# A change to a kernel

A Trainium2 kernel in raw Bass. Each change is traced through the code before it is run; then its result is given, and at the end why.

## The inputs

From the reference program:

~~~python
kernel_name = 'mk_perceiver_d4_seqx_r8_05fcd3'
~~~

The reference program's inputs, by name, type and shape:

~~~text
x: float32 [16, 64, 128]
ctx_1024: float32 [16, 1601, 128]
mask_BxS2_bk1: bool [16, 1601]
L0_xattn_Wq: float32 [128, 512]
L0_xattn_Wkv: float32 [128, 1024]
L0_xattn_Wo: float32 [512, 128]
L0_xattn_ln_x_g: float32 [128]
L0_xattn_ln_x_b: float32 [128]
L0_xattn_ln_l_g: float32 [128]
L0_xattn_ln_l_b: float32 [128]
L0_xattn_ln_o_g: float32 [128]
L0_xattn_ln_o_b: float32 [128]
L0_attn_Wq: float32 [64, 128]
L0_attn_Wk: float32 [64, 128]
L0_attn_Wv: float32 [128, 128]
L0_attn_Wog: float32 [128, 128]
L0_attn_Wi: float32 [8, 128]
L0_attn_bi: float32 [8]
L0_attn_Wf: float32 [8, 128]
L0_attn_bf: float32 [8]
L0_attn_ln_w: float32 [128]
L0_attn_ln_b: float32 [128]
L0_attn_Wout: float32 [128, 128]
L0_ffn_Wg: float32 [128, 8]
L0_ffn_W1: float32 [8, 128, 256]
L0_ffn_b1: float32 [8, 256]
L0_ffn_W2: float32 [8, 256, 128]
L0_ffn_b2: float32 [8, 128]
L1_xattn_W_q: float32 [128, 1024]
L1_xattn_W_k: float32 [128, 1024]
L1_xattn_W_v: float32 [128, 1024]
L1_xattn_W_o: float32 [1024, 128]
L1_xattn_b_o: float32 [128]
L1_attn_Wq: float32 [128, 128]
L1_attn_Wk: float32 [128, 128]
L1_attn_fc1_w: float32 [16, 1]
L1_attn_fc1_b: float32 [16]
L1_attn_fc2_w: float32 [128, 16]
L1_attn_fc2_b: float32 [128]
L1_ffn_w12: float32 [8, 512, 128]
L1_ffn_w3: float32 [8, 128, 256]
L1_ffn_gate_w: float32 [8, 128]
L2_xattn_Wq: float32 [128, 128]
L2_xattn_bq: float32 [128]
L2_xattn_Wk: float32 [128, 128]
L2_xattn_bk: float32 [128]
L2_xattn_Wv: float32 [128, 128]
L2_xattn_bv: float32 [128]
L2_attn_ln1_g: float32 [128]
L2_attn_ln1_b: float32 [128]
L2_attn_qkv_w: float32 [384, 128]
L2_attn_proj_w: float32 [128, 128]
L2_attn_proj_b: float32 [128]
L2_attn_pre_w: float32 [16, 16]
L2_attn_pre_b: float32 [16]
L2_attn_post_w: float32 [16, 16]
L2_attn_post_b: float32 [16]
L2_attn_ln2_g: float32 [128]
L2_attn_ln2_b: float32 [128]
L2_attn_fc1_w: float32 [512, 128]
L2_attn_fc1_b: float32 [512]
L2_attn_lnh_g: float32 [512]
L2_attn_lnh_b: float32 [512]
L2_attn_fc2_w: float32 [128, 512]
L2_attn_fc2_b: float32 [128]
L2_attn_gamma1: float32 [128]
L2_attn_gamma2: float32 [128]
L2_ffn_Wg: float32 [128, 8]
L2_ffn_bg: float32 [8]
L2_ffn_W1: float32 [8, 128, 512]
L2_ffn_b1: float32 [8, 512]
L2_ffn_W2: float32 [8, 512, 128]
L2_ffn_b2: float32 [8, 128]
L3_xattn_gamma_x: float32 [128]
L3_xattn_beta_x: float32 [128]
L3_xattn_gamma_l: float32 [128]
L3_xattn_beta_l: float32 [128]
L3_xattn_Wq: float32 [128, 512]
L3_xattn_Wkv: float32 [128, 1024]
L3_xattn_Wo: float32 [512, 128]
L3_attn_Wq_down: float32 [128, 1024]
L3_attn_Wk_down: float32 [128, 1024]
L3_attn_Wv_down: float32 [128, 1024]
L3_attn_Wq_up_c: float32 [64, 4]
L3_attn_Wq_up_e: float32 [64, 4]
L3_attn_Wk_up_c: float32 [64, 4]
L3_attn_Wk_up_e: float32 [64, 4]
L3_attn_Wv_up: float32 [64, 8]
L3_attn_Wc: float32 [128, 128]
L3_ffn_wf: float32 [128, 128]
L3_ffn_uf: float32 [128, 128]
L3_ffn_bf: float32 [128]
L3_ffn_wi: float32 [128, 128]
L3_ffn_ui: float32 [128, 128]
L3_ffn_bi: float32 [128]
L3_ffn_wc: float32 [128, 128]
L3_ffn_uc: float32 [128, 128]
L3_ffn_bc: float32 [128]
L3_ffn_wo: float32 [128, 128]
L3_ffn_uo: float32 [128, 128]
L3_ffn_bo: float32 [128]
L3_ffn_in_c: float32 [128]
~~~

## The kernel

This version passes the check below. Parts that the changes do not touch are left out, as marked.

~~~python
from contextlib import ExitStack
import numpy as np
import concourse.bass as bass
from concourse import mybir
ALU = mybir.AluOpType
ACT = mybir.ActivationFunctionType
AX = mybir.AxisListType.X
F32 = mybir.dt.float32
F32R = mybir.dt.float32r
BF16 = mybir.dt.bfloat16
U8 = mybir.dt.uint8
P = 128
# ... lines 13 to 16 left out
TOKENS = BATCHES * SEQ
# ... lines 18 to 53 left out
def over_tiles(ap, tiles):
    return ap.unsqueeze(1).to_broadcast([ap.shape[0], tiles, ap.shape[1]])
# ... lines 56 to 140 left out
def column_attention_stage(core, name, w, heads, scale, normed=False, first_loads=None):
    nc, lat = core.nc, core.lat
# ... lines 143 to 145 left out
    HALF = 8
# ... lines 147 to 157 left out
    WIDE = D + 1
# ... lines 159 to 193 left out
    with ExitStack() as ctx, ExitStack() as before_batches, ExitStack() as before_sums:
# ... lines 195 to 234 left out
        turned_bank, spare = s.ps("turned_bank", [P, BANK]), s.ps("spare", [P, BANK])
        first_banks = {("context", 0): spare[:], ("context", 3): turned_bank[:], ("queries", 0): acc[:, 0], ("queries", 1): acc[:, 1],
# ... lines 237 to 347 left out
        def _(pe):
            lane = Lane([spare], spare_full, spare_free)
# ... lines 350 to 365 left out
            def fill():
                if lane.count():
                    pe.wait_ge(spare_free, lane.count())
                return spare
# ... lines 370 to 466 left out
            def unit(u):
                for n, step in enumerate(STEPS):
# ... lines 469 to 492 left out
                    if job is None:
# ... lines 494 to 529 left out
                unit(u)
            pe.wait_ge(spare_free, lane.count())
# ... lines 532 to 537 stand in the diff
            if normed:
                normalize_act(nc, act, core.eps(EPS_5), TILES, stats, var_ready, std_ready, 1)
# ... lines 540 to 582 left out
            def take():
                act.wait_ge(spare_full, lane.count() + 1)
                lane.next()
                return spare
# ... lines 587 to 623 left out
            def unit(u):
                for n, step in enumerate(STEPS):
# ... lines 626 to 644 left out
                    if job is None:
# ... lines 646 to 707 left out
        def _(dve):
            lane, splits = Lane([spare], spare_full, spare_free), Lane([spare], spare_full, spare_free)
            if normed:
                normalize_twice_dve(nc, dve, y[:], lat[:], square[:], stats, var_ready, std_ready, 1)
            else:
                normalize_halves_dve(nc, dve, y[:], lat[:], square[:], stats, var_ready, std_ready, 0, y_ready)
# ... lines 714 to 730 left out
            def split_context(b, c):
                hi_rounded()
                emptied(split_chunk(b, c, spare))
            def split_queries(pair, q):
                hi_rounded()
                emptied(split_asked(pair, q, spare[:]))
# ... lines 737 to 770 left out
            def keep_sums(u):
                dve.wait_ge(sums_done, u + 1)
                sums = acc[:, :, 0:2 * WIDE].rearrange("p a (j d) -> p a j d", d=WIDE)
                nc.vector.reciprocal(rinv[:], sums[:, :, :, D])
                dve.drain()
                for a in range(2):
                    kept = nc.vector.tensor_tensor(mixed[:, 2 * a:2 * a + 2, :], sums[:, a, :, 0:D], over_last(rinv[:, a, :], D), ALU.mult)
# ... lines 778 to 802 left out
            def finish(job):
                if job[0] == "mixed":
                    dve.wait_ge(spare_full, lane.count() + 1)
                    of_g, of = job[1], job[2]
                    emptied(nc.vector.tensor_copy(mixedT[:, of // 2 % 2, HALF * of_g:HALF * (of_g + 1), of % 2, :],
                                                  spare[:].rearrange("p (h i) -> p h i", i=SEQ)))
# ... lines 809 to 827 left out
            def unit(u, job):
                for n, step in enumerate(STEPS):
# ... lines 830 to 833 left out
                    for k in step:
                        if u < UNITS:
                            see_tile(u, k)
                        if k == step.start and job is not None:
# ... lines 838 to 877 left out
            if normed:
# ... lines 879 to 886 left out
                nc.vector.tensor_tensor(lat[:], lat[:], y[:], ALU.add)
            else:
                nc.vector.tensor_tensor(lat[:], lat[:], turned, ALU.add)
def rotary_attention_stage(core, name, w, heads, scale):
    nc, lat = core.nc, core.lat
# ... lines 892 to 898 left out
    WIDE, OWN = KEYS + 2, SEQ + 2
# ... lines 900 to 906 left out
    HALF = KT // 2
# ... lines 908 to 911 left out
    BETWEEN = {0: {1: "queries"}, 1: {1: 0, 2: 1}, 2: {1: 2, 2: 3}, 3: {2: "output"}}
    PARTS = [[(q[0], len(q), P)] if q[-1] < CT - 1 else [(CT - 1, 1, TAIL), (CT, 1, OWN)] for q in QUADS]
    with ExitStack() as ctx, ExitStack() as before_batches:
# ... lines 915 to 942 left out
        score = s.ps("score", [P, 4 * BANK])
        bank_a = s.ps("bank_a", [P, BANK])
        bank_p = [s.ps(f"bank_p{i}", [P, BANK]) for i in range(2)]
        sums = s.ps("sums", [P, BANK])
# ... lines 947 to 957 left out
        first_banks = (bank_a, sums, score[:, 2 * BANK:3 * BANK], score[:, 3 * BANK:4 * BANK])
# ... lines 959 to 966 left out
        def lanes():
            return {"A": Lane([bank_a], a_full, a_free), "P": Lane(bank_p, projected_full, crossed_ready)}
# ... lines 969 to 1022 left out
        def _(pe):
# ... lines 1024 to 1059 left out
                filled("P", nc.tensor.matmul(bank, wk_hi[:, t, :], lo, start=False, stop=True))
            def scores(pair, parity, t, first=False):
# ... lines 1062 to 1066 left out
                for c, (c0, n) in enumerate(CHUNKS):
                    pe.wait_ge(keys_turned, NC * tile + c + 1)
                    mm = nc.tensor.matmul(score[:, c0:c0 + n], queries[:, pair % 2, parity, t * P:(t + 1) * P],
# ... lines 1070 to 1080 left out
            def sum_context(pair, parity, group, tiles, turned):
# ... lines 1082 to 1088 left out
                for k in tiles:
                    n = tile_of_keys[k][1]
                    mm = nc.tensor.matmul(sums[:, 0:GCOLS], rows[0:n, parity, k, :], probT[0:n, group, k, :],
# ... lines 1092 to 1101 left out
            def batch(pair, parity, first=False, last=False):
                before, after = preceding(pair, parity, 0)[0:2], following(pair, parity, R - 1)[0:2]
                turned = lane["A"].count()
                for t in range(R):
# ... lines 1106 to 1109 left out
                    for j in range(len(QUADS)):
                        sums, between = not (first and back), BETWEEN[t].get(j)
# ... lines 1112 to 1120 left out
                        if sums:
# ... lines 1122 to 1128 left out
                        elif between is not None and not last:
                            turn_context(*after, between)
                        if sums and behind:
# ... lines 1132 to 1146 left out
            def first_context(c):
# ... lines 1148 to 1152 left out
                for k in range(c0 // P, -(-(c0 + n) // P)):
                    size = tile_of_keys[k][1]
# ... lines 1155 to 1163 stand in the diff
                project(0, 0, 0, c)
            pe.wait_ge(w_loaded, LOADS)
# ... lines 1166 to 1185 left out
            pe.wait_ge(a_free, lane["A"].count())
            pe.wait_ge(exp_done, BATCHES * R)
# ... lines 1188 to 1193 stand in the diff
            normalize_act(nc, act, core.eps(EPS_5), TILES, stats, var_ready, std_ready, 1)
            normalize_act(nc, act, core.eps(EPS_5), TILES, stats, var_ready, std_ready, 2)
# ... lines 1196 to 1226 left out
            def exps(pair, parity, t):
                which = slice(t % 2, t % 2 + 1)
                act.wait_ge(peak_ready, tile_number(pair, parity, t) + 1)
                nc.scalar.activation(prob[:, t % 2, 0:KEYS], score[:, 0:KEYS], ACT.Exp, bias=neg_peak[:, which], scale=scale,
# ... lines 1231 to 1241 left out
            def keep_sums(pair, parity, group):
                act.wait_ge(sums_done, (pair * 2 + parity) * GROUPS + group + 1)
                nc.scalar.copy(mixed[:, group * 4:(group + 1) * 4, parity, :], sums[:, 0:GCOLS].rearrange("p (h i) -> p h i", i=SEQ))\
# ... lines 1245 to 1247 left out
            def batch(pair, parity, first=False, last=False):
                before, after = preceding(pair, parity, 0)[0:2], following(pair, parity, R - 1)[0:2]
                for t in range(R):
# ... lines 1251 to 1255 left out
                    for j in range(len(QUADS)):
# ... lines 1257 to 1273 left out
                        elif between is not None and not last:
# ... lines 1275 to 1297 left out
            keep_turned_act(nc, act, yT, (score[:, 0:BANK], score[:, BANK:2 * BANK]), y_turned, 1, yT_kept)
# ... lines 1299 to 1385 left out
        def _(dve):
# ... lines 1387 to 1400 left out
            def maximum(pair, parity, t):
                tile, which = tile_number(pair, parity, t), t % 2
                for h, (c0, n) in enumerate(HALVES):
                    dve.wait_ge(score_half, 2 * tile + h + 1)
                    nc.vector.tensor_reduce(peak[:, h:h + 1], score[:, c0:c0 + n], AX, ALU.max)
# ... lines 1406 to 1420 left out
            normalize_twice_dve(nc, dve, y[:], lat[:], square[:], stats, var_ready, std_ready, 1)
# ... lines 1422 to 1447 left out
            nc.vector.tensor_tensor(lat[:], lat[:], score[:, 0:TOKENS].rearrange("p (t d) -> p t d", d=D), ALU.add)
def single_head_stage(core, name, w, opening):
    nc, lat = core.nc, core.lat
# ... lines 1451 to 1458 left out
    with ExitStack() as ctx:
# ... lines 1460 to 1473 left out
        score = s.ps("score", [P, 4 * BANK])
        lane_bank = [s.ps(f"lane{i}", [P, BANK]) for i in range(3)]
        sums = s.ps("sums", [P, BANK])
# ... lines 1477 to 1489 left out
        first_banks = (score[:, 2 * BANK:3 * BANK], score[:, 3 * BANK:4 * BANK], sums[:])
        def lanes():
            return {"A": Lane(lane_bank[0:2], act_full, act_free), "D": Lane(lane_bank[2:3], dve_full, dve_free)}
# ... lines 1493 to 1511 left out
        def _(pe):
            lane = lanes()
            pe.wait_ge(w_loaded, opening.W_LOADS)
            for n, source in enumerate((wq, wk)):
                turn = nc.tensor.transpose(score[:, n * P:(n + 1) * P], source[:], core.ident[:])
# ... lines 1517 to 1531 left out
            turn_tiles_pe(nc, pe, core.ident[:], y[:], lane_bank[0:2], y_ready, 1, y_turned, by_halves=True)
            pe.wait_ge(w_kept, 1)
            nc.tensor.matmul(score[:, BANK:BANK + D], wT[:, 0, :], wT[:, 1, :], start=True, stop=True)
            nc.tensor.matmul(score[:, BANK + D:BANK + D + 1], wT[:, 1, :], bq[:], start=True, stop=True)\
# ... lines 1536 to 1563 left out
            def scores(pair, first=False):
                if not first:
                    pe.wait_ge(exp_done, pair)
                for c, (c0, n) in enumerate(CHUNKS):
                    for h in range(2):
                        mm = nc.tensor.matmul(score[h * SEQ:(h + 1) * SEQ, c0:c0 + n], queries[:, h * SEQ:(h + 1) * SEQ],
# ... lines 1570 to 1580 left out
            def sum_context(pair, parity, tiles, turned, first=False):
# ... lines 1582 to 1586 left out
                for k in tiles:
                    n = tile_of_keys[k][1]
                    for h in range(2):
                        mm = nc.tensor.matmul(sums[h * SEQ:(h + 1) * SEQ, 0:D], probT[0:n, k, h * SEQ:(h + 1) * SEQ],
# ... lines 1591 to 1618 left out
            turn_tiles_pe(nc, pe, core.ident[:], mixed[:], lane_bank[0:2], sums_kept, PAIRS, mixed_turned)
            pe.wait_ge(exp_done, PAIRS)
            pe.wait_ge(mixedT_kept, 2)
# ... lines 1622 to 1627 stand in the diff
            def keep_first(n):
                h, c = ALL_CTX[n]
# ... lines 1630 to 1637 left out
            nc.scalar.copy(wT[:].rearrange("p n d -> p (n d)"), score[:, 0:2 * P]).then_inc(w_kept, 1)
            for n in range(len(ALL_CTX) - 2, len(ALL_CTX)):
                keep_first(n)
            keep_turned_act(nc, act, yT, lane_bank[0:2], y_turned, 1, yT_kept)
            act.wait_ge(w_turned, 2)
            nc.scalar.copy(fold_qk[:], score[:, BANK:BANK + D])
            nc.scalar.copy(query_bias[:], score[:, BANK + D:BANK + D + 1]).then_inc(w_kept, 1)
# ... lines 1645 to 1657 left out
            def exps(pair):
                act.wait_ge(peak_ready, pair + 1)
                nc.scalar.activation(prob[:], score[:, 0:CTX], ACT.Exp, bias=neg_peak[:], scale=SCALE, accum_out=rsum[:])\
                    .then_inc(exp_done, 1)
            def keep_sums(pair):
                act.wait_ge(sums_done, pair + 1)
                nc.scalar.copy(mixed[:, bass.ds(pair, 1), :].rearrange("p a d -> p (a d)"), sums[:, 0:D]).then_inc(sums_kept, 1)
# ... lines 1665 to 1689 left out
            keep_turned_act(nc, act, mixedT, lane_bank[0:2], mixed_turned, 1, mixedT_kept)
# ... lines 1691 to 1715 left out
        def _(dve):
            lane = lanes()
            normalize_halves_dve(nc, dve, y[:], lat[:], square[:], stats, var_ready, std_ready, 0, y_ready)
# ... lines 1719 to 1729 left out
            def maximum(pair):
                for h, (c0, n) in enumerate(HALVES):
                    dve.wait_ge(score_half, 2 * pair + h + 1)
                    nc.vector.tensor_reduce(peak[:, h:h + 1], score[:, c0:c0 + n], AX, ALU.max)
# ... lines 1734 to 1762 left out
            nc.vector.tensor_tensor(lat[:], lat[:], over_tiles(bv_rows[:], TILES), ALU.add)
            dve.drain()
            dve.wait_ge(out_done, 1)
            nc.vector.tensor_tensor(lat[:], lat[:], score[:, 0:TOKENS].rearrange("p (t d) -> p t d", d=D), ALU.add)
def top2_mask_dve(nc, dve, prob, rank, low, mask, work):
# ... lines 1768 to 1770 left out
    for source, chosen in ((prob, first), (rest, mask)):
# ... lines 1772 to 1781 left out
        if chosen is first:
# ... lines 1783 to 1786 left out
def moe_stage(core, name, kind, wg, w1, b1, w2, b2, bg=None, load_next=None):
    nc, lat = core.nc, core.lat
    E = 8
    swiglu = kind == "swiglu"
    H = w2.shape[2] if swiglu else w1.shape[2]
    C = H // P
    WIDE = (2 if swiglu else 1) * H
    with ExitStack() as ctx:
# ... lines 1795 to 1811 left out
        if swiglu:
# ... lines 1813 to 1816 left out
        else:
# ... lines 1818 to 1821 left out
            if bg is not None:
                bg_sb = s.sb("bg", [P, E])
        hid = [s.ps(f"hid{i}", [P, TOKENS]) for i in range(2)]
        mix = s.ps("mix", [P, TILES, D])
        aux = [s.ps(f"aux{i}", [P, BANK]) for i in range(2)]
# ... lines 1827 to 1841 left out
        def _(sp):
            if swiglu:
# ... lines 1844 to 1850 left out
            else:
# ... lines 1852 to 1854 left out
                if bg is not None:
# ... lines 1856 to 1863 left out
                if load_next is not None:
                    load_next(sp)
# ... lines 1866 to 1871 stand in the diff
                turn = nc.tensor.transpose(aux[t // 4][:, (t % 4) * D:(t % 4 + 1) * D], y[:, t, :], core.ident[:])
# ... lines 1873 to 1875 left out
            def turn_weights(e):
# ... lines 1877 to 1882 left out
                for c in range(WIDE // P):
                    turn = nc.tensor.transpose(aux[0][:, c * P:(c + 1) * P], w1_rows[:, e, c, :], core.ident[:])
                turn.then_inc(w_turned, 1)
                pe.wait_ge(w2_loaded[min(e, 1)], 16)
                for c in range(C):
                    turn = nc.tensor.transpose(aux[1][:, c * P:(c + 1) * P], w2_rows[:, e, c * P:(c + 1) * P], core.ident[:])
                turn.then_inc(w_turned, 1)
# ... lines 1890 to 1895 stand in the diff
                                         start=True, stop=True)
            score.then_inc(logits_done, 1)
            if swiglu:
# ... lines 1899 to 1906 left out
            def expert_hidden(e):
                pe.wait_ge(w_split, e + 1)
                for c in range(C):
                    j = e * C + c
                    if swiglu:
                        for half in range(2):
                            if j:
                                pe.wait_ge(h_ready, 2 * (j - 1) + half + 1)
                            hidden_half(hid[0], e, c * P, half)
                            hidden_half(hid[1], e, H + c * P, half)
                    else:
                        if j >= 2:
                            pe.wait_ge(h_ready, j - 1)
                        for half in range(2):
                            hidden_half(hid[j % 2], e, c * P, half)
            def expert_out(e):
                if swiglu:
# ... lines 1924 to 1933 left out
                for t in range(TILES):
                    for c in range(C):
# ... lines 1936 to 1941 stand in the diff
            for e in range(E):
                if e == 1 and not swiglu:
                    pe.wait_ge(gate_ready, 1)
                    for t in range(TILES):
                        turn = nc.tensor.transpose(aux[t // 4][0:E, (t % 4) * P:(t % 4 + 1) * P], gate[:, t, :],
# ... lines 1947 to 1950 left out
                if swiglu and e + 2 < E:
                    turn_weights(e + 2)
                expert_out(e)
            if not swiglu:
                pe.wait_ge(gateT_ready, 1)
                pe.wait_ge(mix_used, E)
# ... lines 1957 to 1962 stand in the diff
                for e in range(E):
# ... lines 1964 to 1969 left out
        def _(act):
            normalize_halves_act(nc, act, core.eps(EPS_5), TILES, square, stats, var_ready, std_ready, 0)
            def keep_weights(e):
                act.wait_ge(w_turned, 2 * e + 1)
                nc.scalar.copy(w1_hi[:, e, :], aux[0][:, 0:WIDE]).then_inc(w_rounded, 1)
                act.wait_ge(w_turned, 2 * e + 2)
                nc.scalar.copy(w2_sb[:, e].rearrange("p c d -> p (c d)"), aux[1][:, 0:C * P]).then_inc(w2_kept, 1)
            act.wait_ge(y_turned, 1)
            nc.scalar.copy(yT_hi[:, 0:BANK], aux[0][:]).then_inc(yT_rounded, 1)
            act.wait_ge(yT_ready, 1)
            nc.scalar.copy(yT_hi[:, BANK:2 * BANK], aux[1][:]).then_inc(yT_rounded, 1)
            if swiglu:
                act.wait_ge(wg_turned, 1)
                nc.scalar.copy(wg_sb[:], hid[0][:, 0:E]).then_inc(wg_kept, 1)
# ... lines 1984 to 1986 left out
            def hidden_of(e):
                for c in range(C):
                    j = e * C + c
                    if swiglu:
                        for half in range(2):
# ... lines 1992 to 1994 left out
                            nc.scalar.activation(silu[:, half, :], hid[0][:, half * BANK:(half + 1) * BANK], ACT.Silu)\
                                .then_inc(silu_done, 1)
                    else:
# ... lines 1998 to 2000 left out
                        nc.scalar.activation(hT[:, e % 2, c, :], hid[j % 2][:],
                                             ACT.Relu if kind == "relu" else ACT.Gelu,
                                             bias=b1_sb[:, e, c:c + 1]).then_inc(h_ready, 1)
            if not swiglu:
                act.wait_ge(bias_loaded, 16 * E)
            for e in range(E):
                hidden_of(e)
                if swiglu and e + 1 < E:
                    keep_weights(e + 1)
                if e == 1 and not swiglu:
                    act.wait_ge(gate_turned, 1)
                    for half in range(2):
                        last = nc.scalar.copy(gateT[:, half * BANK:(half + 1) * BANK], aux[half][0:E, :])
                    last.then_inc(gateT_ready, 1)
        @block.vector
        def _(dve):
            normalize_halves_dve(nc, dve, y[:], lat[:], square[:], stats, var_ready, std_ready, 0, y_ready)
            dve.wait_ge(y_turned, 2)
            nc.vector.tensor_copy(yT[:, BANK:2 * BANK], aux[1][:]).then_inc(yT_ready, 1)
            dve.wait_ge(yT_rounded, 1)
            nc.vector.tensor_copy(yT[:, 0:BANK], aux[0][:]).then_inc(yT_ready, 1)
            for half in range(2):
                part = slice(half * BANK, (half + 1) * BANK)
                dve.wait_ge(yT_rounded, half + 1)
                nc.vector.tensor_tensor(yT_lo[:, part], aux[half][:], yT_hi[:, part], ALU.subtract).then_inc(yT_split, 1)
            scores = logits.rearrange("p (t e) -> p t e", e=E)
            peak, total = norm[:, 0, :], norm[:, 1, :]
            def split_weights(e):
                dve.wait_ge(w_rounded, e + 1)
                nc.vector.tensor_tensor(w1_lo[:, e, :], aux[0][:, 0:WIDE], w1_hi[:, e, :], ALU.subtract).then_inc(w_split, 1)
            def take_logits():
                dve.wait_ge(logits_done, 1)
                if bg is not None:
# ... lines 2034 to 2040 left out
            def mask_and_sum():
                dve.wait_ge(exp_done, 1)
                if swiglu:
# ... lines 2044 to 2049 left out
                nc.vector.tensor_tensor(gate[:] if swiglu else prob[:], prob[:], over_last(total, E), ALU.mult)
# ... lines 2051 to 2066 left out
            def gate_products(e, c):
                j = e * C + c
                for half in range(2):
# ... lines 2070 to 2074 left out
                    nc.vector.tensor_tensor(hT[:, e % 2, c, part], hid[1][:, part], silu[:, half, :], ALU.mult).then_inc(h_ready, 1)
# ... lines 2076 to 2088 left out
            if swiglu:
# ... lines 2090 to 2100 left out
            for e in range(E):
                if swiglu and e + 1 < E:
# ... lines 2103 to 2106 left out
                mix_in(e)
            if not swiglu:
# ... lines 2109 to 2114 stand in the diff
        if by_halves and t == 4:
            pe.wait_ge(ready, ready_at + 1)
# ... lines 2117 to 2119 left out
def keep_turned_act(nc, act, out, banks, turned, turned_at, kept, scale=None, bias=None):
    for half in range(len(banks)):
        act.wait_ge(turned, turned_at + half)
        dst = out[:, half * BANK:(half + 1) * BANK]
        if scale is None:
# ... lines 2125 to 2129 left out
def mlstm_stage(core, name, w):
    nc, lat = core.nc, core.lat
    NH, DQK, DV, CAP = 8, 8, 16, 15.0
    PAIRS, HALF, WITH_SUM = TILES, P // 2, DV + 1
    QD = NH * DQK
    AT_K, AT_V, AT_I, WIDE = QD, 2 * QD, 2 * QD + NH * DV, 2 * QD + NH * DV + 2 * NH
    with ExitStack() as ctx:
# ... lines 2137 to 2163 left out
        bank = [s.ps(f"bank{i}", [P, BANK]) for i in range(8)]
# ... lines 2165 to 2184 left out
        def _(sp):
# ... lines 2186 to 2192 left out
                sp.dma_start(dst[:], w[src]).then_inc(out_w_loaded, 16)
            sp.dma_start(gain[:], w["ln_w"].partition_broadcast(P)).then_inc(late_loaded, 16)
# ... lines 2195 to 2200 stand in the diff
            for rows in (wq_rows, wk_rows, wv_rows, wi_rows, wf_rows):
                n = rows.shape[0]
# ... lines 2203 to 2220 left out
            pe.wait_ge(out_w_loaded, 16 * 2)
# ... lines 2222 to 2227 stand in the diff
            turn.then_inc(gates_turned, 1)
            pe.wait_ge(out_w_kept, 1)
            for t in range(TILES):
# ... lines 2231 to 2236 stand in the diff
                                           core.ident[0:HALF, 0:HALF])
# ... lines 2238 to 2256 left out
            def sums(p):
# ... lines 2258 to 2267 left out
            for p in range(PAIRS):
                shifts(p)
                scores(p)
                if p >= 2:
# ... lines 2272 to 2283 stand in the diff
            keep_turned_act(nc, act, yT, bank[0:2], y_turned, 1, yT_kept)
# ... lines 2285 to 2317 left out
            def keep_sums(p):
                act.wait_ge(num_done, p + 1)
                for h in range(2):
                    for b in range(2):
                        sums = num_bank[p % 2][h * HALF:(h + 1) * HALF, 0:2 * NH * WITH_SUM]
                        kept = nc.scalar.copy(num[b * HALF:(b + 1) * HALF, p, :, h, :],
                                              sums.rearrange("r (j b h v) -> r j b h v", b=2, h=2, v=WITH_SUM)[:, :, b, h, :])
# ... lines 2325 to 2349 left out
        def _(dve):
            normalize_halves_dve(nc, dve, y[:], lat[:], square[:], stats, var_ready, std_ready, 0, y_ready)
# ... lines 2352 to 2429 left out
            for half in range(2):
                part = lat[:, 4 * half:4 * half + 4, :]
                nc.vector.tensor_tensor(part, part, bank[4 + half][:].rearrange("p (t d) -> p t d", d=D), ALU.add)
def causal_exp_stage(core, name, w):
    nc, lat = core.nc, core.lat
    INNER = 16
    with ExitStack() as ctx:
# ... lines 2437 to 2457 left out
        bank = [s.ps(f"bank{i}", [P, BANK]) for i in range(6)]
# ... lines 2459 to 2470 left out
        def _(sp):
            for dst, src in ((rows[:, 0, :], w["Wq"]), (rows[:, 1, :], w["Wk"]), (fc2_rows[:], w["fc2_w"]),
# ... lines 2473 to 2475 left out
                             (fc2_b[:], w["fc2_b"].partition_broadcast(P))):
# ... lines 2477 to 2482 stand in the diff
            nc.tensor.transpose(bank[3][0:INNER, 0:D], fc2_rows[:], core.ident[:]).then_inc(w_turned, 1)
# ... lines 2484 to 2486 left out
            for t in range(TILES):
                mm = nc.tensor.matmul(bank[2 + t // 2][:, (t % 2) * 2 * D:(t % 2 + 1) * 2 * D], yT[:, t * P:(t + 1) * P],
# ... lines 2489 to 2515 stand in the diff
            act.wait_ge(w_turned, 1)
# ... lines 2517 to 2535 left out
        def _(dve):
            normalize_halves_dve(nc, dve, y[:], lat[:], square[:], stats, var_ready, std_ready, 0, y_ready)
# ... lines 2538 to 2561 left out
            nc.vector.tensor_tensor(lat[:], lat[:], over_tiles(fc2_b[:], TILES), ALU.add)
            dve.drain()
            for h in range(2):
                part = lat[:, 4 * h:4 * h + 4, :]
                nc.vector.tensor_tensor(part, part, bank[4 + h][:].rearrange("p (t d) -> p t d", d=D), ALU.add)
def projected_mlp_stage(core, name, w):
    nc, lat = core.nc, core.lat
    HID = 512
    C = HID // P
    with ExitStack() as ctx:
# ... lines 2572 to 2581 left out
        hid = s.sb("hid", [P, TILES, HID])
        hidT = s.sb("hidT", [P, 2, C, P])
        bank = [s.ps(f"bank{i}", [P, BANK]) for i in range(8)]
# ... lines 2585 to 2608 left out
        def _(pe):
# ... lines 2610 to 2614 left out
            nc.tensor.transpose(bank[4][:, 0:D], ahead.proj_rows[:], core.ident[:]).then_inc(w_turned, 1)
            pe.wait_ge(ahead.down_loaded, ahead.DOWN_LOADS)
# ... lines 2617 to 2622 stand in the diff
                        else ahead.gate_rows[:, 4 * j + i, :]
                    turn = nc.tensor.transpose(bank[5 + n % 3][:, i * P:(i + 1) * P], rows, core.ident[:])
# ... lines 2625 to 2642 left out
            for t in range(TILES):
                if t == 3:
                    pe.wait_ge(heads_kept, 1)
                if t >= 4:
# ... lines 2647 to 2652 stand in the diff
                    if t >= 2:
                        pe.wait_ge(hidT_act, t - 1)
                        pe.wait_ge(hidT_dve, t - 1)
                    for c in range(C):
                        turn = nc.tensor.transpose(half_bank(t, c), hid[:, t, c * P:(c + 1) * P],
                                                   core.ident[:])
                    turn.then_inc(hid_turned, 1)
                if t >= 1:
                    u = t - 1
                    pe.wait_ge(hidT_act, t)
                    pe.wait_ge(hidT_dve, t)
                    for c in range(C):
# ... lines 2665 to 2670 stand in the diff
                kind, j = LATER[n]
                act.wait_ge(later_turned, n + 1)
# ... lines 2673 to 2691 left out
            for t in range(TILES):
                act.wait_ge(hid_biased, t + 1)
                nc.scalar.activation(hid[:, t, :], hid[:, t, :], ACT.Gelu).then_inc(gelu_done, 1)
# ... lines 2695 to 2702 left out
        def _(dve):
            first = square[:, :, 0:D]
            normalize_halves_dve(nc, dve, x[:], lat[:], first, stats, var_ready, std_ready, 0, x_ready)
# ... lines 2706 to 2730 left out
            def measure(t):
                dve.wait_ge(gelu_done, t + 1)
                nc.vector.bn_stats(moments[:, t, :], hid[:, t, :])
            for t in range(TILES):
                dve.wait_ge(hid_done, t + 1)
                nc.vector.tensor_tensor(hid[:, t, :], bank[4 + t % 4][:], fc1_b[:], ALU.add).then_inc(hid_biased, 1)
                if t >= 2:
                    measure(t - 2)
            nc.vector.tensor_tensor(lat[:], lat[:], x[:], ALU.add)
# ... lines 2740 to 2749 left out
            def normalise(t):
                nc.vector.tensor_scalar(hid[:, t, :], hid[:, t, :], mean_var[:, t, 0:1], rstd[:, t:t + 1],
# ... lines 2752 to 2762 left out
            nc.vector.tensor_tensor(lat[:], lat[:], over_tiles(row["fc2_b"][:], TILES), ALU.add)
# ... lines 2764 to 2768 left out
            nc.vector.tensor_tensor(lat[:], lat[:], z[:], ALU.add)
def latent_attention_stage(core, name, w):
    nc, lat = core.nc, core.lat
    NH, DH, DHE = 16, 8, 4
    UP = 3 * DHE
    DV = DH + 1
    with ExitStack() as ctx:
# ... lines 2776 to 2795 left out
        score = [s.ps(f"score{i}", [P, NH * SEQ]) for i in range(2)]
        bank = [s.ps(f"bank{i}", [P, BANK]) for i in range(4)]
# ... lines 2798 to 2804 left out
        prob_turned, probT_kept, mixed_done, mixed_kept = (s.sem("prob_turned"), s.sem("probT_kept"), s.sem("mixed_done"),
                                                           s.sem("mixed_kept"))
# ... lines 2807 to 2810 left out
        def _(sp):
# ... lines 2812 to 2814 left out
            sp.dma_start(own_head[:], core.w["c_own_head"]).then_inc(loaded, 16)
# ... lines 2816 to 2821 stand in the diff
                if t >= 2:
# ... lines 2823 to 2826 left out
            for b in range(BATCHES):
                if b % 4 == 0 and b >= 8:
                    pe.wait_ge(v_kept, b // 4 - 1)
                mm = nc.tensor.matmul(bank[(b // 4) % 2][:, (b % 4) * D:(b % 4 + 1) * D],
                                      y_twice[:, b].rearrange("p n j -> p (n j)"), headsV[:].rearrange("p h d -> p (h d)"),
# ... lines 2832 to 2837 stand in the diff
                    t = (j % 2) * 4 + i
                    turn = nc.tensor.transpose(score[j // 2][:, (j % 2) * BANK + i * P:(j % 2) * BANK + (i + 1) * P],
# ... lines 2840 to 2842 left out
            def scores(t):
# ... lines 2844 to 2849 left out
                for half in range(2):
                    for b in (2 * t, 2 * t + 1):
                        mm = nc.tensor.matmul(score[t % 2][(b % 2) * SEQ:(b % 2 + 1) * SEQ, half * BANK:(half + 1) * BANK],
                                              qT[:, b * SEQ:(b + 1) * SEQ],
                                              k_diag[:, b % 4].rearrange("p h j -> p (h j)")[:, half * BANK:(half + 1) * BANK],
                                              start=True, stop=True)
# ... lines 2856 to 2861 stand in the diff
                        pe.wait_ge(probT_kept, 2 * (t - 1) + half + 1)
                    for i in range(4):
                        pair = 4 * half + i
                        turn = nc.tensor.transpose(bank[half][:, i * P:(i + 1) * P],
                                                   prob[:, t % 2].rearrange("p h j -> p (h j)")[:, pair * P:(pair + 1) * P],
# ... lines 2867 to 2874 stand in the diff
                        mm = nc.tensor.matmul(bank[2 + t % 2][rows, pair * 2 * DV:(pair + 1) * 2 * DV],
# ... lines 2876 to 2880 left out
            for t in range(TILES):
                if t + 1 < TILES:
                    scores(t + 1)
# ... lines 2884 to 2894 stand in the diff
            keep_turned_act(nc, act, yT, bank[0:2], y_turned, 1, yT_kept)
# ... lines 2896 to 2902 left out
            for j in range(4):
                act.wait_ge(rot_turned, j + 1)
                nc.scalar.copy((kT if j < 2 else qT)[:, (j % 2) * BANK:(j % 2 + 1) * BANK],
                               score[j // 2][:, (j % 2) * BANK:(j % 2 + 1) * BANK]).then_inc(rotT_kept, 1)
# ... lines 2907 to 2924 left out
        def _(dve):
            normalize_halves_dve(nc, dve, y[:], lat[:], square[:], stats, var_ready, std_ready, 0, y_ready)
# ... lines 2927 to 2953 left out
            def shift(t):
                dve.wait_ge(score_done, 2 * t + 2)
                rows = prob[:, t % 2]
                nc.vector.tensor_tensor(rows, score[t % 2][:].rearrange("p (h j) -> p h j", j=SEQ),
# ... lines 2958 to 2962 left out
            def normalise(t):
                dve.wait_ge(mixed_done, t + 1)
                sums = bank[2 + t % 2][:, 0:NH * DV].rearrange("p (h d) -> p h d", d=DV)
                nc.vector.reciprocal(rsum[:, t % 2, :], sums[:, :, DH])
                dve.drain()
                nc.vector.tensor_tensor(mixed[:, t, :].rearrange("p (h d) -> p h d", d=DH), sums[:, :, 0:DH],
                                        over_last(rsum[:, t % 2, :], DH), ALU.mult).then_inc(mixed_kept, 1)
# ... lines 2970 to 2977 left out
            for half in range(2):
                part = lat[:, 4 * half:4 * half + 4, :]
                nc.vector.tensor_tensor(part, part, bank[2 + half][:].rearrange("p (t d) -> p t d", d=D), ALU.add)
def gated_recurrence_stage(core, name, w):
    nc, lat = core.nc, core.lat
    STEPS = BATCHES
    F, I, G = 0, 1, 2
    with ExitStack() as ctx:
# ... lines 2986 to 2991 left out
        gates = s.sb("gates", [P, 3, SEQ])
# ... lines 2993 to 2999 stand in the diff
        y_ready, y_turned, yT_kept = s.sem("y_ready"), s.sem("y_turned"), s.sem("yT_kept")
# ... lines 3001 to 3005 left out
        def _(sp):
            with nc.allow_non_contiguous_dma("bias columns"):
                for n, src in enumerate(("bf", "bi", "bc", "bo", "in_c")):
# ... lines 3009 to 3015 stand in the diff
                    before = step - len(banks_of[gate])
# ... lines 3017 to 3020 left out
            token_part(0)
# ... lines 3022 to 3027 stand in the diff
                        .then_inc(pre_done, 1)
# ... lines 3029 to 3043 left out
        def _(act):
# ... lines 3045 to 3047 left out
            for step in range(STEPS):
                for gate, func in ((F, ACT.Sigmoid), (I, ACT.Sigmoid), (G, ACT.Tanh)):
                    act.wait_ge(pre_done, 3 * step + gate + 1)
                    if step >= 1 and gate == F:
# ... lines 3052 to 3059 left out
        def _(dve):
            normalize_halves_dve(nc, dve, y[:], lat[:], square[:], stats, var_ready, std_ready, 0, y_ready)
# ... lines 3062 to 3064 left out
            for step in range(STEPS):
                dve.wait_ge(gates_done, 3 * step + 1)
                nc.vector.tensor_tensor(kept[:], state[:], gates[:, F, :], ALU.mult)
                dve.wait_ge(gates_done, 3 * step + 3)
                nc.vector.tensor_tensor(added[:], gates[:, I, :], gates[:, G, :], ALU.mult)
# ... lines 3070 to 3072 left out
            for half in range(2):
                dve.wait_ge(out_turned, half + 1)
                part = lat[:, 4 * half:4 * half + 4, :]
# ... lines 3076 to 3108 left out
        self.core, self.w = core, w
# ... lines 3110 to 3134 left out
        self.core, self.w = core, w
# ... lines 3136 to 3146 left out
class Core:
    def __init__(self, nc, lat, ident, small):
        self.nc, self.lat, self.ident, self.small = nc, lat, ident, small
# ... lines 3150 to 3184 left out
STAGES = {
# ... lines 3186 to 3192 left out
    "L1_ffn": lambda core, w: moe_stage(core, "L1_ffn", "swiglu", w["L1_ffn_gate_w"], w["L1_ffn_w12"], None,
# ... lines 3194 to 3202 left out
def build(nc, w, out, stages=tuple(STAGES)):
    with ExitStack() as ctx:
        Stage.resting = Resting()
        s = Stage(nc, ctx, "all")
        lat = s.sb("lat", [P, TILES, D])
        ident = s.sb("ident", [P, P])
        small = s.sb("small", [P, 16])
        loaded, stored = s.sem("loaded"), s.sem("stored")
        core = Core(nc, lat, ident, small)
        core.w = w
        core.ctx_hat = nc.dram_tensor("context_normalised", (BATCHES, CTX, D), F32, kind="Internal").ap()
        with nc.Block() as block:
            @block.sync
            def _(sp):
                sp.dma_start(lat[:], w["x"].rearrange("(t b) i d -> (b i) t d", b=2)).then_inc(loaded, 16)
# ... lines 3218 to 3236 left out
        with nc.Block() as block:
            @block.sync
            def _(sp):
                sp.dma_start(out.rearrange("(t b) i d -> (b i) t d", b=2), lat[:]).then_inc(stored, 16)
# ... lines 3241 to 3254 left out
~~~

## The check

Each version is built for the chip and then run in the instruction-level simulator with its race detector on. The run must end, and the outputs must be finite and agree with the reference within bounds. A version can fail by a data race, a semaphore race, a deadlock, NaN or inf, wrong values, a read of memory that it has not written, or a refusal by the build. The simulator fills memory that was never written with NaN and refuses most reads of bytes that still belong to an earlier tile.

## Change 1, to the kernel above

~~~diff
--- before.py
+++ after.py
@@ -532,6 +532,7 @@
             for t in range(TILES):
                 turn = nc.tensor.transpose(ring[:, t * P:(t + 1) * P], outT[:, t * P:(t + 1) * P], core.ident[:])
             turn.then_inc(out_turned, 1)
+            keep_clock_pe(nc, core, spare[:, 0:2 * P], 14 if normed else 3, over_tiles(core.ident[:], 2))
         @block.scalar
         def _(act):
             lane = Lane([spare], spare_full, spare_free)
@@ -1155,9 +1156,11 @@
                     turn = nc.tensor.transpose(first_banks[c][:, k * P - c0:k * P - c0 + size], gained[0:size, 0, k, :],
                                                core.ident[0:size, 0:size])
                 turn.then_inc(first_full, 1)
+            keep_clock_pe(nc, core, bank_p[0][:, 0:2 * P], 18)
             pe.wait_ge(cleared, 2)
             for c in range(len(CTX_CHUNKS)):
                 first_context(c)
+            keep_clock_pe(nc, core, bank_p[0][:, 0:2 * P], 4)
             turn_tiles_pe(nc, pe, core.ident[:], y[:], (score[:, 0:BANK], score[:, BANK:2 * BANK]), y_ready, 1, y_turned)
             pe.wait_ge(wk_split, 1)
             for c in range(2):
@@ -1188,6 +1191,7 @@
             for t in range(TILES):
                 turn = nc.tensor.transpose(score[:, t * P:(t + 1) * P], outT[:, t * P:(t + 1) * P], core.ident[:])
             turn.then_inc(out_turned, 1)
+            keep_clock_pe(nc, core, sums[:, 0:2 * P], 3, over_tiles(core.ident[:], 2))
         @block.scalar
         def _(act):
             lane = lanes()
@@ -1622,6 +1626,7 @@
             for t in range(TILES):
                 mm = nc.tensor.matmul(score[:, t * P:(t + 1) * P], mixedT[:, t * P:(t + 1) * P], wv[:], start=True, stop=True)
             mm.then_inc(out_done, 1)
+            keep_clock_pe(nc, core, lane_bank[0][:, 0:2 * P], 3, over_tiles(core.ident[:], 2))
         @block.scalar
         def _(act):
             lane = lanes()
@@ -1866,6 +1871,7 @@
         gate_loads = 2 if bg is not None else 1
         @block.tensor
         def _(pe):
+            keep_clock_pe(nc, core, hid[0][:, 0:2 * P], 9)
             for t in range(TILES):
                 if t % 4 == 0:
                     pe.wait_ge(y_ready, t // 4 + 1)
@@ -1890,6 +1896,7 @@
             if swiglu:
                 nc.tensor.transpose(hid[0][:, 0:E], wg_rows[:], core.ident[0:E, 0:E]).then_inc(wg_turned, 1)
                 pe.wait_ge(wg_kept, 1)
+            keep_clock_pe(nc, core, hid[1][:, 0:2 * P], 3)
             pe.wait_ge(yT_ready, 2)
             for t in range(TILES):
                 score = nc.tensor.matmul(logits[:, t * E:(t + 1) * E], yT[:, t * P:(t + 1) * P], wg_sb[:],
@@ -1936,6 +1943,8 @@
                         out = nc.tensor.matmul(mix[:, t, :], hT[:, e % 2, c, t * P:(t + 1) * P], w2_sb[:, e, c, :],
                                                start=(c == 0), stop=(c == C - 1))
                 out.then_inc(mix_done, 1)
+            if swiglu:
+                keep_clock_pe(nc, core, hid[1][:, 0:2 * P], 2)
             expert_hidden(0)
             if swiglu:
                 turn_weights(1)
@@ -1957,6 +1966,7 @@
                 for t in range(TILES):
                     out = nc.tensor.matmul(mix[:, t, :], gateT[:, t * P:(t + 1) * P], b2_sb[:], start=True, stop=True)
                 out.then_inc(mix_done, 1)
+            keep_clock_pe(nc, core, aux[0][:, 0:2 * P], 3, over_tiles(core.ident[:], 2))
         if not swiglu:
             @block.gpsimd
             def _(pool):
@@ -2109,6 +2119,9 @@
                 mix_in(E)
                 dve.drain()
             nc.vector.tensor_tensor(lat[:], lat[:], acc[:], ALU.add)
+def keep_clock_pe(nc, core, out, times, moving=None):
+    for _ in range(times):
+        nc.tensor.matmul(out, core.ident[:], core.lat[:, 0:2, :] if moving is None else moving, start=True, stop=True)
 def turn_tiles_pe(nc, pe, ident, source, banks, ready, ready_at, turned, by_halves=False):
     pe.wait_ge(ready, ready_at)
     for t in range(source.shape[1]):
@@ -2195,6 +2208,7 @@
             sp.dma_start(shift[:], w["ln_b"].partition_broadcast(P)).then_inc(late_loaded, 16)
         @block.tensor
         def _(pe):
+            keep_clock_pe(nc, core, bank[7][:, 0:2 * P], 9)
             turn_tiles_pe(nc, pe, core.ident[:], y[:], bank[0:2], y_ready, 1, y_turned, by_halves=True)
             pe.wait_ge(w_loaded, 16 * 5)
             at = 0
@@ -2222,6 +2236,7 @@
             for n, rows in enumerate((wog_rows, wout_rows)):
                 turn = nc.tensor.transpose(bank[3][:, n * D:(n + 1) * D], rows[:], core.ident[:])
             turn.then_inc(out_w_turned, 1)
+            keep_clock_pe(nc, core, bank[7][:, 0:2 * P], 5)
             pe.wait_ge(gates_ready, 1)
             for g in range(2):
                 turn = nc.tensor.transpose(bank[7][0:HALF, g * P:(g + 1) * P], gates[:, g, :], core.ident[:])
@@ -2231,6 +2246,7 @@
                 mm = nc.tensor.matmul(bank[2 + t // 4][:, (t % 4) * D:(t % 4 + 1) * D], yT[:, t * P:(t + 1) * P], wogT[:],
                                       start=True, stop=True)
             mm.then_inc(og_done, 1)
+            keep_clock_pe(nc, core, bank[4][:, 0:2 * P], 2)
             pe.wait_ge(scanned, 1)
             for n in range(2):
                 turn = nc.tensor.transpose(bank[7][:, 2 * P + n * HALF:2 * P + (n + 1) * HALF], scans[:, 2 * n, :],
@@ -2272,12 +2288,14 @@
                     sums(p - 2)
             sums(PAIRS - 2)
             sums(PAIRS - 1)
+            keep_clock_pe(nc, core, bank[5][:, 0:2 * P], 26)
             turn_tiles_pe(nc, pe, core.ident[:], h_tok[:], bank[2:4], h_gated, 1, h_turned)
             pe.wait_ge(hT_kept, 2)
             for t in range(TILES):
                 mm = nc.tensor.matmul(bank[4 + t // 4][:, (t % 4) * D:(t % 4 + 1) * D], hT[:, t * P:(t + 1) * P], woutT[:],
                                       start=True, stop=True)
             mm.then_inc(out_done, 1)
+            keep_clock_pe(nc, core, bank[7][:, 0:2 * P], 3, over_tiles(core.ident[:], 2))
         @block.scalar
         def _(act):
             normalize_halves_act(nc, act, core.eps(EPS_5), TILES, square, stats, var_ready, std_ready, 0)
@@ -2477,6 +2495,7 @@
                 sp.dma_start(dst, src).then_inc(loaded, 16)
         @block.tensor
         def _(pe):
+            keep_clock_pe(nc, core, bank[5][:, 0:2 * P], 9)
             pe.wait_ge(loaded, 16 * LOADS)
             for n in range(2):
                 nc.tensor.transpose(bank[2][:, n * D:(n + 1) * D], rows[:, n, :], core.ident[:])
@@ -2489,27 +2508,32 @@
                                       wT[:], start=True, stop=True)
                 if t % 2:
                     mm.then_inc(qk_done, 1)
+            keep_clock_pe(nc, core, bank[0][:, 0:2 * P], 9)
             pe.wait_ge(qk_turned_by_pos, 1)
             for n in range(2 * TILES):
                 turn = nc.tensor.transpose(bank16[n // 8][:, (n % 8) * P:(n % 8 + 1) * P], qk[:, n, :], ident16[:])
                 if n % 8 == 7:
                     turn.then_inc(qk_turned, 1)
+            keep_clock_pe(nc, core, bank[4][:, 0:2 * P], 3)
             pe.wait_ge(qkT_kept, 2)
             for b in range(BATCHES):
                 t, rows_of = b // 2, slice((b % 2) * SEQ, (b % 2 + 1) * SEQ)
                 mm = nc.tensor.matmul(bank[0][rows_of, t * SEQ:(t + 1) * SEQ], qkT[:, 2 * t, rows_of],
                                       qkT[:, 2 * t + 1, rows_of], start=True, stop=True)
             mm.then_inc(scores_done, 1)
+            keep_clock_pe(nc, core, bank[4][:, 0:2 * P], 8)
             pe.wait_ge(hidden_ready, 1)
             for t in range(TILES):
                 turn = nc.tensor.transpose(bank[2 + t // 4][0:INNER, (t % 4) * P:(t % 4 + 1) * P], hidden[:, t, :],
                                            core.ident[:])
             turn.then_inc(hidden_turned, 1)
+            keep_clock_pe(nc, core, bank[0][:, 0:2 * P], 2)
             pe.wait_ge(hiddenT_kept, 2)
             for t in range(TILES):
                 mm = nc.tensor.matmul(bank[4 + t // 4][:, (t % 4) * D:(t % 4 + 1) * D], hiddenT[:, t * P:(t + 1) * P],
                                       fc2T[:], start=True, stop=True)
             mm.then_inc(out_done, 1)
+            keep_clock_pe(nc, core, bank[0][:, 0:2 * P], 3, over_tiles(core.ident[:], 2))
         @block.scalar
         def _(act):
             normalize_halves_act(nc, act, core.eps(EPS_5), TILES, square, stats, var_ready, std_ready, 0)
@@ -2617,6 +2641,7 @@
             pe.wait_ge(ahead.gate_loaded, ahead.GATE_LOADS)
             for n, (kind, j) in enumerate(LATER):
                 if n >= 3:
+                    keep_clock_pe(nc, core, bank[1][:, 0:2 * P], 2)
                     pe.wait_ge(later_kept, n - 2)
                 for i in range(4):
                     rows = ahead.down[:, j // 2, ((j % 2) * 4 + i) * P:((j % 2) * 4 + i + 1) * P] if kind == "down" \
@@ -2647,6 +2672,7 @@
                     pe.wait_ge(hid_biased, t - 3)
                 nc.tensor.matmul(bank[4 + t % 4][:], zT[:, t * P:(t + 1) * P], fc1T[:], start=True, stop=True)\
                     .then_inc(hid_done, 1)
+            keep_clock_pe(nc, core, bank[0][:, 0:2 * P], 14, over_tiles(core.ident[:], 2))
             for t in range(TILES + 1):
                 if t < TILES:
                     pe.wait_ge(hid_ready, t + 1)
@@ -2665,6 +2691,7 @@
                         mm = nc.tensor.matmul(bank[2 + u // 4][:, (u % 4) * D:(u % 4 + 1) * D], hidT[:, u % 2, c, :],
                                               fc2T[:, c, :], start=(c == 0), stop=(c == C - 1))
             mm.then_inc(out_done, 1)
+            keep_clock_pe(nc, core, bank[0][:, 0:2 * P], 5, over_tiles(core.ident[:], 2))
         @block.scalar
         def _(act):
             def keep_later(n):
@@ -2816,6 +2843,7 @@
             sp.dma_start(parity[:], core.w["c_parity"]).then_inc(loaded, 16)
         @block.tensor
         def _(pe):
+            keep_clock_pe(nc, core, bank[3][:, 0:2 * P], 9)
             turn_tiles_pe(nc, pe, core.ident[:], y[:], bank[0:2], y_ready, 1, y_turned, by_halves=True)
             pe.wait_ge(yT_kept, 2)
             for t in range(TILES):
@@ -2832,6 +2860,7 @@
                                       start=True, stop=True)
                 if b % 4 == 3:
                     mm.then_inc(v_done, 1)
+            keep_clock_pe(nc, core, score[1][:, 0:2 * P], 8)
             pe.wait_ge(rot_ready, 2)
             for j in range(4):
                 for i in range(4):
@@ -2856,6 +2885,9 @@
                         if half == 1:
                             mm.then_inc(score_done, 1)
             def mix(t):
+                if t >= 2:
+                    pe.wait_ge(mixed_kept, t - 1)
+                keep_clock_pe(nc, core, bank[2 + t % 2][:, 2 * P:4 * P], 1 if t else 6)
                 pe.wait_ge(exp_done, t + 1)
                 for half in range(2):
                     if t >= 1:
@@ -2867,8 +2899,6 @@
                                                    core.ident[:])
                     turn.then_inc(prob_turned, 1)
                 pe.wait_ge(probT_kept, 2 * t + 2)
-                if t >= 2:
-                    pe.wait_ge(mixed_kept, t - 1)
                 for pair in range(NH // 2):
                     for b in (2 * t, 2 * t + 1):
                         rows = slice((b % 2) * SEQ, (b % 2 + 1) * SEQ)
@@ -2884,11 +2914,13 @@
                 mix(t)
             pe.wait_ge(loaded, 16 * LOADS)
             turn_tiles_pe(nc, pe, core.ident[:], mixed[:], bank[0:2], mixed_kept, TILES, mixed_turned)
+            keep_clock_pe(nc, core, score[0][:, 0:2 * P], 3)
             pe.wait_ge(mixedT_kept, 2)
             for t in range(TILES):
                 mm = nc.tensor.matmul(bank[2 + t // 4][:, (t % 4) * D:(t % 4 + 1) * D], mixedT[:, t * P:(t + 1) * P], wc[:],
                                       start=True, stop=True)
             mm.then_inc(out_done, 1)
+            keep_clock_pe(nc, core, score[0][:, 0:2 * P], 4, over_tiles(core.ident[:], 2))
         @block.scalar
         def _(act):
             normalize_halves_act(nc, act, core.eps(EPS_5), TILES, square, stats, var_ready, std_ready, 0)
@@ -2993,7 +3025,7 @@
         kept, added = s.sb("kept", [P, SEQ]), s.sb("added", [P, SEQ])
         outT = s.sb("outT", [P, TOKENS])
         bank = [s.ps(f"bank{i}", [P, BANK]) for i in range(8)]
-        banks_of = {F: (bank[4], bank[7], bank[0]), I: (bank[5], bank[2], bank[1]), G: (bank[6], bank[3])}
+        banks_of = {F: (bank[4], bank[7], bank[0]), I: (bank[5], bank[2]), G: (bank[6], bank[3])}
         def gate_part(gate, step):
             return banks_of[gate][step % len(banks_of[gate])][:, 0:SEQ]
         loaded, var_ready, std_ready = s.sem("loaded"), s.sem("var_ready"), s.sem("std_ready")
@@ -3009,7 +3041,9 @@
                     sp.dma_start(bias[:, n:n + 1], column(w[src])).then_inc(loaded, 16)
         @block.tensor
         def _(pe):
+            keep_clock_pe(nc, core, bank[7][:, 0:2 * P], 9)
             turn_tiles_pe(nc, pe, core.ident[:], y[:], bank[0:2], y_ready, 1, y_turned, by_halves=True)
+            keep_clock_pe(nc, core, bank[7][:, 0:2 * P], 3)
             pe.wait_ge(yT_kept, 2)
             def token_part(step):
                 for gate in (F, I, G):
@@ -3022,6 +3056,7 @@
             for step in range(STEPS):
                 if step + 1 < STEPS:
                     token_part(step + 1)
+                    keep_clock_pe(nc, core, bank[1][:, 0:2 * P], 1)
                 pe.wait_ge(state_ready, step + 1)
                 for gate in (F, I, G):
                     nc.tensor.matmul(gate_part(gate, step), wT[:, 4 + gate, :], state[:], start=False, stop=True)\
~~~

### Trace

1. The hunks in order:
 - Column: `spare`, 14 or 3 matmuls after `out_turned`, moving operand `ident`.
 - Rotary: `bank_p[0]` 18 and 4 times with `lat`; `sums` 3 times with `ident`.
 - Single head: `lane_bank[0]`, 3 times, `ident`.
 - MoE: `hid[0]` 9, `hid[1]` 3, `hid[1]` 2 (swiglu), `aux[0]` 3 with `ident`.
 - Helper `keep_clock_pe`: start/stop matmuls, no increment.
 - mLSTM: `bank[7]` 9 and 5, `bank[4]` 2, `bank[5]` 26, `bank[7]` 3 with `ident`.
 - Causal: `bank[5]` 9, `bank[0]` 9, `bank[4]` 3 and 8, `bank[0]` 2, `bank[0]` 3 with `ident`.
 - Projected MLP: `bank[1]` 2 per `n >= 3`, `bank[0]` 14 and 5 with `ident`.
 - Latent: `bank[3]` 9, `score[1]` 8, `bank[2 + t % 2]` columns 256:512 in `mix`, with the `mixed_kept` wait moved up; `score[0]` 3 and 4.
 - Recurrence: `banks_of[I]` shrinks from 3 banks to 2; `bank[7]` 9 and 3, `bank[1]` once per step but the last.

2. Helper legality. Stationary `ident` is [128,128] fp32 and moving is `lat[:, 0:2, :]` or `over_tiles(ident, 2)`, both [128,2,128], so 256 columns. The output is 256 fp32 = 1024 bytes, within one 2048-byte bank. The Trainium skill's PSUM page limits a matmul output to one bank; every slice starts at column 0 or 256 of a bank, so the limit holds. A broadcast source only repeats reads. `lat` and `ident` are loaded before the stages, in the opening block.

3. Does PE read `lat` while DVE writes it? In causal, the printed end is `lat += fc2_b`, `dve.drain()`, then the additions from `bank[4 + h]`, with no wait between them. For those reads to follow the output matmuls, the `out_done` wait has to precede all three. The last `lat` filler (`bank[0]`, 2) precedes `mm.then_inc(out_done, 1)` on PE, where matmuls complete in order. The filler after it moves `ident`. In projected MLP, `lat += x` follows eight waits up to `hid_done` 8; the `bank[1]` fillers precede those matmuls and the 14 after them move `ident`. In single head, `lat += bv_rows` precedes `out_done`, and its only filler moves `ident`. MoE's printed `lat` write is the final add; the end filler moves `ident`. No conflict in the printed lines.

4. Column: `pe.wait_ge(spare_free, lane.count())` comes before the ring transposes, so all readers of `spare` are finished. Rotary: the first 18 on `bank_p[0]` precede any printed projection, since `project(0, 0, 0, c)` comes after `wk_split`; the 4 likewise, as `first_context` uses `first_banks`, which has no `bank_p`. The `sums = not (first and back)` name is local to `batch`, so at PE level `sums` is the PSUM tile. It was last read by ACT `keep_sums`, upstream of the output now transposed. Single head: `mixedT_kept` 2 means ACT has read `lane_bank[0]`.

5. MoE: `hid[0]` first holds the 9 fillers, then the `wg` transpose, ordered on PE. Who owns `logits`? Its definition is in a left-out line. If it lay in the first bank of `hid[1]`, the swiglu filler could meet DVE's read. `expert_hidden(0)` writes the same bank next for swiglu; its waits are `w_split` and, for `j` = 0, no `h_ready`. A placement there would need a left-out wait, so nothing printed shows a fault. `aux[0]` at the end: for swiglu the last weights (e = 7) are read by ACT and DVE before `w_split` 8, which `expert_hidden(7)` awaits; otherwise `gateT_ready` is awaited. Both reads close.

6. mLSTM: the first filler on `bank[7]` is at stage start. The 5 fillers before `gates_ready` go into `bank[7]`, which may have held a projection; lines 2203 to 2220 are left out, so this stays unproved. `bank[4]` before `scanned` has the same open point. The 26 on `bank[5]` follow `sums(PAIRS - 1)`; `bank[5]` is then output territory and its earlier readers are left out. At the end `bank[7]` is apart from DVE's reads in `bank[4 + half]`.

7. Causal: products lie in banks 2 + t // 2, that is 2 to 5. `bank[0]` held yT and was read before yT served as stationary operand. The `bank[4]` fillers come after `qk_turned_by_pos`, which depends on the products being read. `bank[0]` scores are read before `hidden_ready`, awaited before the 2 fillers. DVE finally reads 4 and 5 while PE fills 0. All separate.

8. Projected MLP: `bank[1]` while LATER runs uses 5, 6, 7; its other users at that time are in left-out lines. `bank[0]` 14 times comes after `zT` was consumed; at the end, `hidT_act` and `hidT_dve` 8 cover all reads of the half banks.

9. Latent `mix`. t = 0: six fillers to `bank[2]`, no wait. t = 1: one to `bank[3]`. t = 2: `mixed_kept >= 1`, so `normalise(0)` has ended reading `bank[2]`, then the filler. t = 7: `mixed_kept >= 6`, so `normalise(5)` is done with `bank[3]`. Columns 256:512 miss 0:144, and the bank conflict the PSUM page warns of is closed by the moved wait. Could the earlier wait deadlock? At t = 2, `normalise(0)` needs `mixed_done` 1, given by PE in `mix(0)`. The DVE loop is left out; a cycle would need it to require `mix(2)` transposes before `normalise(0)`, two tiles late, and no printed line says that.

10. `score[1]` before `rot_ready`: the projection output bank is in left-out lines; the first printed users of `score` are the rotated transposes after that wait. `score[0]` after `mixed_kept` 8 has had all shifts done.

11. Recurrence: `gate_part(I, step)` now alternates 5, 2. `before = step - len(banks_of[gate])` follows the length: for I at step 2 it is 0, at step 15 it is 13. `token_part(step + 1)` thus needs the gates of step - 1, which `state_ready` for the present step already required; G ran the same spacing. `bank[1]` is free after `yT_kept` 2. F's first use of `bank[7]` is `token_part(1)`, behind the fillers on PE. No cycle and no bank clash.

12. The forecast is a pass. The riskiest printed access is the filler in the `mix` banks, closed by `pe.wait_ge(mixed_kept, t - 1)` placed ahead of it. The remaining doubt is a bank race at mLSTM `bank[7]`/`bank[4]`, latent `score[1]` or MoE `hid[1]`, whose earlier readers are in left-out lines.

Verdict before the run: it passes the check (chance of passing: 73 in 100).

### Result

The version passed the check. It also gave the right result on a Trainium2 chip.

## Why change 1 passed

A near version failed with a data race:

~~~text
RaceCondition: Single-core race (core 0)
WRITE(all_lat) without proper synchronization with prior op READ(all_lat) which is PE instruction #2183, but this WRITE is only synchronized with PE instructions through #2169.
Prior Instruction I-3237 :  PE Matmult out=[dt.float32@L0_xattn_spare_set:[[512, 128], [1, 256]]] in=[dt.float32@all_lat_set:[[1024, 128], [1, 256]], dt.float32@all_ident_set:[[128, 128], [1, 128]]] start_tensor_calc=True stop_tensor_calc=True tile_size=(128, 128) tile_position=(0, 0) 
[cut]
~~~

From that version to this one (the hunks that bear on the fault; 8 others are left out):

~~~diff
--- before.py
+++ after.py
@@ -533,5 +533,5 @@
                 turn = nc.tensor.transpose(ring[:, t * P:(t + 1) * P], outT[:, t * P:(t + 1) * P], core.ident[:])
             turn.then_inc(out_turned, 1)
-            keep_clock_pe(nc, core, spare[:, 0:2 * P], 14 if normed else 3)
+            keep_clock_pe(nc, core, spare[:, 0:2 * P], 14 if normed else 3, over_tiles(core.ident[:], 2))
         @block.scalar
         def _(act):
@@ -2120,7 +2120,7 @@
                 dve.drain()
             nc.vector.tensor_tensor(lat[:], lat[:], acc[:], ALU.add)
-def keep_clock_pe(nc, core, out, times):
+def keep_clock_pe(nc, core, out, times, moving=None):
     for _ in range(times):
-        nc.tensor.matmul(out, core.ident[:], core.lat[:, 0:2, :], start=True, stop=True)
+        nc.tensor.matmul(out, core.ident[:], core.lat[:, 0:2, :] if moving is None else moving, start=True, stop=True)
 def turn_tiles_pe(nc, pe, ident, source, banks, ready, ready_at, turned, by_halves=False):
     pe.wait_ge(ready, ready_at)
~~~

The easiest place to break is the end of a stage. There PE runs fillers after its last increment, while DVE, released by that increment, updates `lat`.

In the column stage `turn.then_inc(out_turned, 1)` is followed by up to 14 fillers, and nothing printed increments after them. In the near version each filler read `core.lat[:, 0:2, :]`. The message shows a WRITE of `all_lat` synchronized with PE only through #2169, and a prior READ at #2183 into `L0_xattn_spare_set`. The gap is 14, which fits `14 if normed`. The write is likely the normed branch's `nc.vector.tensor_tensor(lat[:], lat[:], y[:], ALU.add)`, since the message names no DVE instruction.

The passing call adds `over_tiles(core.ident[:], 2)`, which the new `moving` parameter of `keep_clock_pe` takes. `ident` is not written by any printed stage line, so the tail reads need no ordering against `lat`.

The fillers that still read `lat` stand before a later PE increment. In causal, for example, the last of them precedes `mm.then_inc(out_done, 1)`. Matmuls complete in program order (Trainium skill, TensorE page), so a DVE wait on that increment covers them.

The deciding rule comes from the message: a write must be synchronized with the latest earlier read, not merely with the last useful result.

The trace in hindsight. The forecast was right. Step 3 decided it: it asked whether PE reads `lat` while DVE writes it, and noted that the fillers after the increment move `ident`. It did not walk the column stage, where the near version failed, and step 12 called the `mix` filler the riskiest access instead.

Step 11 is false in "which `state_ready` for the present step already required". `token_part(step + 1)` stands before `pe.wait_ge(state_ready, step + 1)`; only `state_ready >= step` had been awaited by then. The wait that guards bank reuse follows `before` in left-out lines.

Steps 5, 6, 8, 9 and 10 left doubts resting on left-out lines: `logits`, mLSTM banks 7, 4 and 5, `bank[1]`, the latent DVE loop and `score[1]`. The simulator pass settles them for the checker; the chip result shows only right values there.

To carry over. When filler matmuls are added after a stage's last semaphore increment, check that every operand they read, as well as the bank they write, is left alone by the engines that the increment releases.
